# A change to a kernel

A Trainium2 kernel in raw Bass. Each change is traced through the code before it is run; then its result is given, and at the end why.

## The inputs

From the reference program:

~~~python
kernel_name = 'mk_conv_preact_d4_conv_nchw256_r4_1f32fe'
~~~

The reference program's inputs, by name, type and shape:

~~~text
x: float32 [16, 64, 16, 16]
L0_conv_pre_w: float32 [64, 64]
L0_conv_pre_b: float32 [64]
L0_conv_pre_gn_g: float32 [64]
L0_conv_pre_gn_b: float32 [64]
L0_conv_sp_w1: float32 [64, 16]
L0_conv_sp_b1: float32 [16]
L0_conv_sp_w2: float32 [16, 16]
L0_conv_sp_b2: float32 [16]
L0_conv_alpha_w: float32 [16, 24]
L0_conv_alpha_b: float32 [24]
L0_conv_mu_w: float32 [16, 24]
L0_conv_mu_b: float32 [24]
L0_conv_sigma_w: float32 [16, 24]
L0_conv_sigma_b: float32 [24]
L0_conv_mix_w: float32 [16, 24]
L0_conv_mix_b: float32 [24]
L0_conv_gate_w: float32 [16, 4]
L0_conv_gate_b: float32 [4]
L0_conv_post_w: float32 [64, 64]
L0_conv_post_b: float32 [64]
L0_conv_post_gn_g: float32 [64]
L0_conv_post_gn_b: float32 [64]
L1_conv_W_in: float32 [296, 64]
L1_conv_conv_w: float32 [160, 1, 3, 3]
L1_conv_conv_b: float32 [160]
L1_conv_dt_bias: float32 [8]
L1_conv_A_log: float32 [8]
L1_conv_D: float32 [8]
L1_conv_ln_g: float32 [128]
L1_conv_ln_b: float32 [128]
L1_conv_W_out: float32 [64, 128]
L2_conv_Wq: float32 [64, 64]
L2_conv_bq: float32 [64]
L2_conv_Wk: float32 [64, 64]
L2_conv_bk: float32 [64]
L2_conv_Wv: float32 [64, 64]
L2_conv_bv: float32 [64]
L2_conv_Wo: float32 [64, 64]
L2_conv_bo: float32 [64]
L3_conv_weight: float32 [64, 64, 3, 3]
L3_conv_bias: float32 [64]
L3_conv_off_w: float32 [18, 64, 3, 3]
L3_conv_off_b: float32 [18]
L3_conv_mask_w: float32 [9, 64, 3, 3]
L3_conv_mask_b: float32 [9]
~~~

## The kernel

This version passes the check below. Parts that the changes do not touch are left out, as marked.

~~~python
from contextlib import ExitStack
import numpy as np
import concourse.bass as bass
from concourse import mybir
F32 = mybir.dt.float32
BF16 = mybir.dt.bfloat16
ALU = mybir.AluOpType
ACT = mybir.ActivationFunctionType
AX = mybir.AxisListType
B, C, H, W = 16, 64, 16, 16
N = H * W
P = 128
NP = B // 2
# ... lines 14 to 17 left out
HP, WP = H + 2, W + 2
W3 = 3
NH2, HD2 = 8, 8
NQ = B // 4
WEIGHED = (2, 3, 4, 5, 6, 7)
ONES_PAIR = 1.0019378662109375
def ds(start, size):
    return bass.ds(start, size)
def from_turn(n, first):
    return not isinstance(n, int) or n >= first
# ... lines 28 to 36 left out
    def sb(self, name, shape, dt=F32):
        return self.ctx.enter_context(self.nc.sbuf_tensor(f"{self.name}_{name}", shape, dt))
# ... lines 39 to 42 left out
    def sems(self, names):
        return [self.sem(n) for n in names.split()]
class Steps:
    def __init__(self, eng, sem, n=0):
        self.eng, self.sem, self.n = eng, sem, n
    def __call__(self, ins):
        ins.then_inc(self.sem, 1)
        self.n += 1
        self.eng.wait_ge(self.sem, self.n)
    def free(self, ins):
        ins.then_inc(self.sem, 1)
        self.n += 1
    def settle(self):
        self.eng.wait_ge(self.sem, self.n)
class NormSignals:
    def __init__(self, mem):
        self.own, self.stats_ready, self.mean_ready, self.sp_ready, self.spread_ready, self.var_ready, self.sd_ready = (
            mem.sems("norm_own norm_stats norm_mean norm_sp norm_spread norm_var norm_sd"))
        self.norms = self.own_steps = 0
        self.x_bn, self.x_stats = mem.sb("x_bn", [P, NP, 6]), mem.sem("x_stats")
class GroupNorm:
    def __init__(self, mem, signals, name, avg, mean, spread, of_x=0):
        self.signals = signals
# ... lines 66 to 70 left out
        self.d, self.sp, self.var, self.sd, self.scale, self.shift = (
            mem.sb(f"{name}_{n}", [P, NP]) for n in ("d", "sp", "var", "sd", "scale", "shift"))
    def vector(self, dve, source=None, bias=None, gamma=None, beta=None):
        on, turn = self.signals, self.turn
        step = Steps(dve, on.own, on.own_steps)
# ... lines 76 to 104 left out
        on.own_steps = step.n
    def tensor(self, pe):
        on, turn = self.signals, self.turn
# ... lines 108 to 111 left out
    def scalar(self, act):
        on, turn = self.signals, self.turn
        act.wait_ge(on.var_ready, turn)
        act.activation(self.sd[:], self.sp[:], ACT.Sqrt).then_inc(on.sd_ready, 1)
class Weights:
    def __init__(self, m, ins):
        shapes = [
            dict(w_pre=[P, P], avg8=[P, P], l0_vec=[P, 6], w_s1=[P, 32], b_s1=[32, 1], w_s2=[32, P], b_s2=[P, 1],
                 same_group=[P, P], w_par=[P, NPAR], b_par=[P, NPAR], w_post=[P, P]),
# ... lines 121 to 127 stand in the diff
        cw = self.tile["conv_w"] = m.sb("conv_w", [P, 6, DI + 32])
        self.loads[1] += [(cw[C * e:C * e + C, 3 * k:3 * k + 3, :], ins["conv_w"][min(2 * k + e, 2):min(2 * k + e, 2) + 1].broadcast_to([C, 3, DI + 32]))
                          for k, e in ((0, 0), (0, 1), (1, 0), (1, 1))]
# ... lines 131 to 136 left out
    def named(self, names):
        return [self.tile[n] for n in names.split()]
def layer0(nc, ins, signals, weights, x, avg2, stacks):
    with Memory(nc, "L0") as m:
        w_pre, w_post, avg8, same_group, w_s1, w_s2, w_par, b_par, b_s1, b_s2, vec = weights.named(
            "w_pre w_post avg8 same_group w_s1 w_s2 w_par b_par b_s1 b_s2 l0_vec")
        xn, z = m.sb("xn", [P, NP, N]), m.sb("z", [P, NP, N])
# ... lines 144 to 151 left out
        gn_1 = GroupNorm(m, signals, "gn_1", avg8, y2[:, 0, 0:NP], y2[:, 2, 0:NP])
        gn_2 = GroupNorm(m, signals, "gn_2", avg8, y1[:, 0, 0:NP], y1[:, 2, 0:NP])
# ... lines 154 to 162 stand in the diff
        with nc.Block() as block:
            @block.gpsimd
# ... lines 165 to 186 left out
            def _(dve):
# ... lines 188 to 192 left out
                for p in range(NP):
                    dve.tensor_scalar(xn[:, p, :], x[:, p, :], gn_x.scale[:, p:p + 1], gn_x.shift[:, p:p + 1],
                                      ALU.mult, ALU.add).then_inc(xn_ready, 1)
                def y1_pair(p):
                    if p % 2 == 0:
                        dve.wait_ge(y1_ready, p // 2 + 1)
                    return y1[:, p, :]
# ... lines 200 to 206 stand in the diff
                dve.wait_ge(par_ready, 1)
                step(dve.tensor_tensor(par[:], par_ps, b_par[:, :].unsqueeze(1).broadcast_to([P, NP, NPAR]), ALU.add))
# ... lines 209 to 229 left out
                step(dve.tensor_tensor(c0[:], alpha[:], mix[:], ALU.mult))
                step(dve.tensor_tensor(c1[:], alpha[:], c0[:], ALU.subtract))
# ... lines 232 to 237 stand in the diff
                        dve.wait_ge(t_ready, k + 1)
                        for j in range(NB):
                            dve.tensor_scalar(poly[:, q, j, :], z[:, ds(k, 1), :], zc1[:, ds(k, 1), j], zc0[:, ds(k, 1), j],
                                              ALU.mult, ALU.add).then_inc(poly_ready, 1)
# ... lines 242 to 321 left out
def send_stack(eng, e, xpad_ready, stack_in, xpad, stack):
    for g in range(NQ):
        eng.wait_ge(xpad_ready, 2 * g + 2)
        src = xpad[:, 2 * g:2 * g + 2, :]
        dst = stack[:, 4 * g:4 * g + 4, :].rearrange("p (n e) s -> p n e s", e=2)
        eng.dma_start(dst[0:C, :, e, :], src[C * e:C * e + C]).then_inc(stack_in[g], 16)
        eng.dma_start(dst[C:P, :, e, 0:(HP - 1) * WP], src[C * e:C * e + C, :, WP:HP * WP]).then_inc(stack_in[g], 16)
def image(stack, b, n=1):
    return stack[:, ds(b, n), :].rearrange("p n (r c) -> p n r c", c=WP)
def tap(stack, b, g, n=1):
# ... lines 332 to 341 left out
def layer1(nc, ins, signals, weights, x, avg2):
    with Memory(nc, "L1") as m:
        w_in, cw, w_z, w_dt, w_out, w_out2, ident, center, ones, quarter, vec = weights.named(
# ... lines 345 to 347 left out
        xpad, stack = m.sb("xpad", [P, NP, HP * WP]), m.sb("stack", [P, B, HP * WP])
        xs, zs, bc = m.sb("xs", [P, 4, N]), m.sb("zs", [P, 4, N]), m.sb("bc", [P, NQ, N])
# ... lines 350 to 367 stand in the diff
                sp.wait_ge(edge_ready, 2)
                send_stack(sp, 0, xpad_ready, stack_in, xpad, stack)
# ... lines 370 to 375 left out
            def _(dve):
                gn.vector(dve)
                dve.wait_ge(edge_ready, 3)
                for p in range(NP):
                    dst = xpad[:, p, :].rearrange("p (r c) -> p r c", c=WP)[:, 1:1 + H, 1:1 + W]
                    dve.tensor_scalar(dst, x[:, p, :].rearrange("p (r c) -> p r c", c=W), gn.scale[:, p:p + 1], gn.shift[:, p:p + 1],
                                      ALU.mult, ALU.add).then_inc(xpad_ready, 1)
                weights.wait(dve, 1)
                dve.tensor_tensor(w_tap[:], cw[:], w_in[:, :].unsqueeze(1).broadcast_to([P, 6, DI + 32]), ALU.mult).then_inc(tap_ready, 1)
                dve.tensor_scalar(w_g[:], w_out[:], vec[:, 3:4], None, ALU.mult).then_inc(g_ready, 1)
# ... lines 386 to 392 stand in the diff
                dve.sem_inc(dt_v, 1)
                dve.wait_ge(dt_ln, 1)
                step(dve.scalar_tensor_tensor(out=da[:], in0=dt[:], scalar=0.0, in1=da[:], op0=ALU.max, op1=ALU.add))
                step(dve.tensor_scalar(da[:], da[:], a_exp[:], None, ALU.mult))
                dve.sem_inc(dt_v, 1)
                dve.wait_ge(da_tps, 1)
                step(dve.tensor_copy(da_t[:].rearrange("p q h j k -> p (q h j) k"), t_ps[:].rearrange("p a j (e k) -> p (a j e) k", k=32)[:, :, 0:NH1]))
# ... lines 400 to 413 stand in the diff
                    dve.wait_ge(added, q + 1)
                    for h in range(2):
                        dve.bn_stats(signals.x_bn[:, ds(2 * q + h, 1), :].rearrange("p i s -> p (i s)"),
                                     x[:, ds(2 * q + h, 1), :].rearrange("p i s -> p (i s)")).then_inc(signals.x_stats, 1)
# ... lines 418 to 455 left out
            def _(act):
# ... lines 457 to 461 left out
                act.wait_ge(dt_v, 1)
                act.activation(dt_e[:], dt_e[:], ACT.Exp).then_inc(dt_exp, 1)
                act.wait_ge(dt_exp, 1)
                act.wait_ge(act_own, 1)
                act.activation(da[:], dt_e[:], ACT.Ln, bias=1.0).then_inc(dt_ln, 1)
# ... lines 467 to 474 stand in the diff
                    act.activation(xs[:], xs_ps[:], ACT.Silu, bias=vec[:, 0:1]).then_inc(acts_ready, 1)
                    act.wait_ge(conv_ready, 2 * q + 2)
# ... lines 477 to 585 left out
def layer2(nc, ins, signals, weights, x, avg2, stacks):
    SLOTS = 8
# ... lines 588 to 596 left out
    with Memory(nc, "L2") as m:
        w_q, w_k, w_v, ident, w_o, b_v, vec = weights.named("w_q w_k w_v ident w_o b_v l2_vec")
        xn = m.sb("xn", [P, NP, N])
        parts = m.sb("parts", [P, 4, 2, 3, 2 * N], BF16)
# ... lines 601 to 603 left out
        full, rest = (e[:, 4 * k:4 * k + 4].rearrange("p (g s) n -> p g s n", s=2) for k in range(2))
        mx, m_neg, m_parts = m.sb("mx", [P, 2, 2, 8]), m.sb("m_neg", [8, 2, N]), m.sb("m_parts", [8, 2, 2, N], BF16)
        ctx, ctx_r, ctx_n, ctx_c = m.sb("ctx", [P, 2, 2, N]), m.sb("ctx_r", [P, 16]), m.sb("ctx_n", [P, 2, 2, 4 * HD2]), m.sb("ctx_c", [P, P])
        ring, ctx_ps, a_ps = m.ps("ring", [P, 6, 2 * N]), m.ps("ctx_ps", [P, 2 * N]), m.ps("a_ps", [P, 2 * N])
# ... lines 608 to 615 stand in the diff
         ctx_copied, o_ready, o_added, v_x_ready, norm_own, passed) = m.sems(
            "max_ps max_read mx_turned m_read m_hi m_ready m_stacked s_ready e_ready ev_done ctx_ready ctx_turned ctx_normed ctx_back "
            "ctx_copied o_ready o_added v_x_ready norm_own passed")
        def store_parts(eng, g):
            for s in range(2):
                eng.wait_ge(parts_ready, 2 * g + s + 1)
                for b in range(2):
                    dst = scratch[s][g].rearrange("t e d p b n -> b (e d p) t n")[b]
                    eng.dma_start(dst, parts[C * b:C * b + C, g, s]).then_inc(stored[2 * g + s], 16)
        def load_stacks(eng, g, s, slots=(0, 6)):
            eng.wait_ge(stacks.filled, 2 * g + 2)
            eng.wait_ge(stored[2 * g + s], 32)
            for slot, part in list(enumerate(((0, 0, 0, 1, 1, 2), (0, 1, 2, 0, 1, 0))[s]))[slots[0]:slots[1]]:
                src = scratch[s][g, part].rearrange("e d p b n -> (e d) (p b n)")
                dst = (q_st, k_st)[s][slot:P:SLOTS, g]
                eng.dma_start(dst.rearrange("r p b n s -> r (p b n s)"), src).then_inc(stacked[g], 16)
        with nc.Block() as block:
            @block.sync
            def _(sp):
                sp.sem_inc(m_stacked, 128)
                def send_maxima(i, j):
# ... lines 637 to 639 left out
                    for h in range(2):
                        for t in range(2):
                            row = C * h + SLOTS * t + TOP
                            dst = q_st[row:row + 1, ds(i, 1), :, b, j // 2, :].rearrange("t i p s -> t (i p) s")
# ... lines 644 to 682 left out
            def _(dve):
                gn.vector(dve)
# ... lines 685 to 691 stand in the diff
                        if g > 1:
# ... lines 693 to 698 stand in the diff
                                      ring[:, 2 * h:2 * h + 2].rearrange("p a (t c) -> p (a t) c", c=P),
                                      b_v[:, :].unsqueeze(1).broadcast_to([P, 8, P]), ALU.add).then_inc(v_all_ready, 1)
# ... lines 701 to 707 left out
                def normalize(n):
                    dve.wait_ge(ctx_turned, n + 1)
                    if n:
                        dve.wait_ge(ctx_back, n)
                    cols = a_ps[:, :].rearrange("p (g q j k) -> p (g q) j k", g=2, q=2, j=4)
                    dve.reciprocal(ctx_r[:].rearrange("p (a j) -> p a j", j=4), cols[:, :, :, HD2]).then_inc(norm_own, 1)
                    dve.wait_ge(norm_own, n + 1)
                    for q in range(2):
                        dve.tensor_tensor(ctx_n[:, q].rearrange("p g (j d) -> p g j d", d=HD2), cols[:, q::2, :, 0:HD2],
                                                 ctx_r[:].rearrange("p (g q j) -> p g q j", g=2, q=2)[:, :, q, :].unsqueeze(3).broadcast_to([P, 2, 4, HD2]),
                                                 ALU.mult).then_inc(ctx_normed, 1)
                def add(n):
# ... lines 720 to 879 left out
def layer3(nc, ins, signals, weights, x, avg2):
    KK = 9
    TN = KK * N
    TW = KK * C // 3
# ... lines 884 to 1014 stand in the diff
                    u, q = KK * n + t, (n + t) % 2
                    more = n < NP - 1
# ... lines 1017 to 1023 left out
                def add(n):
# ... lines 1025 to 1027 left out
                for n in range(NP):
                    more = n < NP - 1
# ... lines 1030 to 1035 left out
                            add(n - 1)
                add(NP - 1)
            @block.scalar
# ... lines 1039 to 1065 stand in the diff
                    act.activation(parts[:, 1, cut], rest[:, j % 2], ACT.Copy).then_inc(mid_ready, 1)
                def take_cols(v, c):
                    act.wait_ge(col_ready, c + 1)
                    if v > 2:
                        act.wait_ge(s_ready, v)
                    act.activation(cols[:, v % 3], col_ps[:, c % 2], ACT.Copy).then_inc(col_read, 1)
                def take_t(b, c, k):
                    act.wait_ge(col_ready, c + 1)
                    act.activation(t_sb[:, b, k // 3, ds(KK * C + k % 3 * TW, TW)], col_ps[:, c % 2, 0:TW], ACT.Copy).then_inc(col_read, 1)
                def norm(n):
                    act.wait_ge(col_ready, 15 * n - 23)
# ... lines 1077 to 1086 stand in the diff
                    more = n < NP - 1
                    for t in range(KK):
                        c = 8 + 15 * n + col_step(t, more)
# ... lines 1090 to 1096 left out
                        if n < NP - 2 and h < len(hat_steps):
                            hat_step, j = hat_steps[h]
                            hat_step(n // 2 + 1, j)
                        if t == KK - 1 and n < NP - 2:
                            norm(n + 2)
            @block.tensor
# ... lines 1103 to 1109 stand in the diff
                            mm = pe.matmul(off_ps(g)[32 * j:32 * j + 32], w_off[:, k, :], tap(stack, 4 * g + j, k), start=(k == 0), stop=False)
# ... lines 1111 to 1116 stand in the diff
                        pe.wait_ge(first_read, w)
                    if from_turn(c, 2):
                        pe.wait_ge(col_read, c - 1)
                    for e, out in ((0, acc[:, b, N:N + TW]), (1, col_ps[:, c % 2, 0:TW])):
                        rows = slice(C * e, C * e + C)
                        mm = pe.matmul(out, xn[rows, b, k // 3 * P:(k // 3 + 1) * P], w_all[rows, k % 3 * TW:(k % 3 + 1) * TW],
                                       start=True, stop=True)
                        mm.then_inc((first_ready, col_ready)[e], 1)
                def spread_rows(v):
                    n, t = divmod(v, KK)
                    pe.wait_ge(s_ready, v + 1)
                    for h in range(2):
                        mm = pe.matmul(row_ps[:, v % 2, h], sel[0:3 * H, h], hats[0:3 * H, n % 2, :, t * N:(t + 1) * N], start=True, stop=True)
                    mm.then_inc(row_ready, 1)
# ... lines 1131 to 1137 stand in the diff
                def samples(n, b, t):
                    u, q = KK * n + t, (b + t) % 2
                    pe.wait_ge(s_ready, u + 3)
                    if t == 0:
                        pe.wait_ge(added, n + 1)
                        pe.wait_ge(col_read, 15 * n + 7 if n else 6)
                        pe.wait_ge(first_read, 6 * n + 6)
                    for h in range(2):
                        for e in range(2):
                            mm = pe.matmul(acc[C * e:C * e + C, b, 0:N], t_sb[:, b, h, (KK * e + t) * C:(KK * e + t + 1) * C],
# ... lines 1148 to 1161 stand in the diff
                        v, c = KK * n + t, 8 + 15 * n + col_step(t, more)
                        if v + 1 < KK * NP:
# ... lines 1164 to 1175 left out
def program(nc, ins, out, layers=4):
    Memory.semaphores = ExitStack()
    with Memory.semaphores, Memory(nc, "all") as m:
        x, avg2 = m.sb("x", [P, NP, N]), m.sb("avg2", [P, P])
        x_out = m.sem("x_out")
        signals = NormSignals(m)
        weights = Weights(m, ins)
# ... lines 1183 to 1201 left out
def lay_out(a):
# ... lines 1203 to 1242 left out
    w_off = np.zeros((2, C, 2, W3, 32), f)
# ... lines 1244 to 1246 left out
    t["w_all"] = np.tile(a["L3_conv_weight"].transpose(1, 2, 3, 0).reshape(C, -1), (2, 1))
    bias = np.concatenate([a["L3_conv_off_b"][0::2], a["L3_conv_off_b"][1::2], a["L3_conv_mask_b"]])
    t["l3_vec"] = np.stack([np.tile(np.pad(bias, (0, 32 - 27)), 4), -(part % C // 4).astype(f), np.tile(a["L3_conv_bias"], 2)], 1)
    k, r = np.divmod(part, 3)
    col = part[None, :]
# ... lines 1252 to 1257 stand in the diff
    w_grid = np.zeros((P, 32), f)
    w_grid[0, :9], w_grid[1, 9:18], w_grid[2, :18] = 1, 1, np.concatenate([tap_y, tap_x]) - 1
# ... lines 1260 to 1262 left out
def kernel(**inputs):
# ... lines 1264 to 1267 left out
    for name, a in lay_out({k: np.asarray(v) for k, v in inputs.items()}).items():
        a = np.ascontiguousarray(a)
        arrays[f"in_{name}"] = a
        ins[name] = nc.dram_tensor(f"in_{name}", a.shape, mybir.dt.from_np(a.dtype), kind="ExternalInput").ap()
# ... lines 1272 to 1275 left out
~~~

## The check

Each version is built for the chip and then run in the instruction-level simulator with its race detector on. The run must end, and the outputs must be finite and agree with the reference within bounds. A version can fail by a data race, a semaphore race, a deadlock, NaN or inf, wrong values, a read of memory that it has not written, or a refusal by the build. The simulator fills memory that was never written with NaN and refuses most reads of bytes that still belong to an earlier tile.

## Change 1, to the kernel above

~~~diff
--- before.py
+++ after.py
@@ -121,7 +121,7 @@
             dict(w_in=[P, DI + 32], w_z=[P, DI], w_dt=[P, 32], w_out=[P, C], w_out2=[P, P], ident=[P, P], center=[P, P],
                  ones=[P, C], quarter=[P, 4], l1_vec=[P, 7]),
             dict(w_q=[P, P], w_k=[P, P], w_v=[P, P], w_o=[P, 2, C], b_v=[P, P], l2_vec=[P, 3]),
-            dict(w_off=[P, 6, 32], w_all=[P, W3 * W3 * C], sel=[P, 3, P], grid=[P, N], w_grid=[P, 32], l3_vec=[P, 3])]
+            dict(w_off=[P, 6, 32], w_all=[P, W3 * W3 * C], sel=[P, 3, P], grid=[P, N], w_grid=[P, 32], to_places=[P, 6, P + C], l3_vec=[P, 3])]
         self.loaded = m.sems("loaded0 loaded1 loaded2 loaded3")
         self.tile = {name: m.sb(name, shape) for layer in shapes for name, shape in layer.items()}
         self.loads = [[(self.tile[name][:], ins[name]) for name in layer] for layer in shapes]
@@ -154,9 +154,9 @@
         s1, s2 = y2[0:32, 4, 0:NP], y2[:, 6, 0:NP]
         par_ps = y2[:, 4, 0:NP * NPAR].rearrange("p (n k) -> p n k", n=NP)
         avg_in, *x_in = m.sems("avg_in x_in0 x_in1")
-        (own, xn_ready, y1_ready, norm1_ready, z_ready, s1_ready, h1_ready, s2_ready, h2_ready, h2_w_ready,
+        (xn_ready, y1_ready, norm1_ready, z_ready, s1_ready, h1_ready, s2_ready, h2_ready, h2_w_ready,
          par_ready, exp_in, exp_out, coef_ready) = m.sems(
-            "own xn_ready y1_ready norm1_ready z_ready s1_ready h1_ready s2_ready h2_ready h2_w_ready "
+            "xn_ready y1_ready norm1_ready z_ready s1_ready h1_ready s2_ready h2_ready h2_w_ready "
             "par_ready exp_in exp_out coef_ready")
         (uu_ready, e_ready, poly_ready, t_ready, t_used, norm2_ready, out_ready, added, odd_added) = m.sems(
             "uu_ready e_ready poly_ready t_ready t_used norm2_ready out_ready added odd_added")
@@ -200,7 +200,7 @@
                 weights.wait(dve, 0)
                 gn_1.vector(dve, y1_pair, vec[:, 0:1], vec[:, 1:2], vec[:, 2:3])
                 dve.sem_inc(norm1_ready, 1)
-                step = Steps(dve, own)
+                step = Steps(dve, signals.own, signals.own_steps)
                 dve.wait_ge(h2_ready, 1)
                 dve.tensor_tensor(h2_w[:], w_par[:, :].unsqueeze(1).broadcast_to([P, NP, NPAR]),
                                   h2[:, :].unsqueeze(2).broadcast_to([P, NP, NPAR]), ALU.mult).then_inc(h2_w_ready, 1)
@@ -232,6 +232,7 @@
                 step(dve.tensor_tensor(zc1[:], c1[:], inv[:], ALU.mult))
                 step(dve.tensor_tensor(zc0[:], c1[:], minus_mu[:], ALU.mult))
                 step(dve.tensor_tensor(zc0[:], zc0[:], c0[:], ALU.add))
+                signals.own_steps = step.n
                 with dve.Fori(0, NP // 2) as i:
                     for q in range(2):
                         k = 2 * i + q
@@ -350,18 +351,18 @@
         b_t, bt_all, da_t, v = m.sb("b_t", [P, 2, 4, 32]), m.sb("bt_all", [P, NQ, 2, 4, DS1]), m.sb("da_t", [P, NQ, 2, 4, NH1]), m.sb("v", [P, 2, 4, DI])
         kv, y, sq = m.sb("kv", [P, 4, DI]), m.sb("y", [P, 4, N]), m.sb("sq", [P, 4, N])
         dt, dt_e, da = zs, y, sq
-        o, var, sd = m.sb("o", [P, 2, N]), m.sb("var", [P, 2, N]), m.sb("sd", [P, 2, N])
+        o, var, lnvar, sd = (m.sb(n, [P, 2, N]) for n in ("o", "var", "lnvar", "sd"))
         xs_ps, z_ps, bc_ps = m.ps("xs_ps", [P, 4, N]), m.ps("z_ps", [P, 4, N]), m.ps("bc_ps", [P, NP])
         t_ps, k_ps = m.ps("t_ps", [P, 2, 4, DI]), m.ps("k_ps", [P, 2, N])
         gn = GroupNorm(m, signals, "gn", avg2, k_ps[:, 0, 0:NP], bc_ps[:], of_x=2)
         t_y = t_ps[:, :, :, :].rearrange("p h j d -> p (h j d)").rearrange("p (j n) -> p j n", n=N)
-        (own, edge_ready, xpad_ready, tap_ready, g_ready, cen_ps, cen_ready, dt_ps, dt_v, dt_exp, dt_ln, act_own, da_tps, bc_conv, bc_ready) = m.sems(
-            "own edge_ready xpad_ready tap_ready g_ready cen_ps cen_ready dt_ps dt_v dt_exp dt_ln act_own da_tps bc_conv bc_ready")
+        (edge_ready, xpad_ready, tap_ready, g_ready, cen_ps, cen_ready, dt_ps, dt_v, dt_exp, dt_ln, act_own, da_tps, bc_conv, bc_ready) = m.sems(
+            "edge_ready xpad_ready tap_ready g_ready cen_ps cen_ready dt_ps dt_v dt_exp dt_ln act_own da_tps bc_conv bc_ready")
         stack_in = m.sems("stack_in0 stack_in1 stack_in2 stack_in3")
         (conv_ready, acts_ready, bt_ready, xt_ready, bt_copied, v_ready, kv_ps, kv_ready, y_ps, y_own, y_ready, cen_y, sq_ready, o_ready,
          var_ready, o_copied) = m.sems(
             "conv_ready acts_ready bt_ready xt_ready bt_copied v_ready kv_ps kv_ready y_ps y_own y_ready cen_y sq_ready o_ready var_ready o_copied")
-        added, scaled, sd_ready = m.sems("added scaled sd_ready")
+        added, scaled, sd_ready, ln_ready = m.sems("added scaled sd_ready ln_ready")
         with nc.Block() as block:
             @block.sync
             def _(sp):
@@ -386,7 +387,7 @@
                 dve.wait_ge(cen_ps, 2)
                 dve.tensor_copy(w_cen[:], k_ps[:, 0, 0:C]).then_inc(cen_ready, 1)
                 dve.tensor_copy(b_out[:], k_ps[:, 0, C:C + 1]).then_inc(cen_ready, 1)
-                step = Steps(dve, own)
+                step = Steps(dve, signals.own, signals.own_steps)
                 dve.wait_ge(dt_ps, 16)
                 step(dve.tensor_scalar(dt[:], t_y, vec[:, 5:6], None, ALU.add))
                 step(dve.scalar_tensor_tensor(out=dt_e[:], in0=dt[:], scalar=-1.0, in1=dt[:], op0=ALU.mult, op1=ALU.min))
@@ -400,14 +401,13 @@
                 dve.wait_ge(bt_ready, 1)
                 step(dve.tensor_copy(bt_all[:].rearrange("p q h j k -> p (q h j) k"),
                                      z_ps[:].rearrange("p q (h j k) -> p (q h j) k", h=2, k=32)[:, :, 0:DS1]))
+                signals.own_steps = step.n
                 dve.sem_inc(y_ready, 2)
                 dve.sem_inc(o_copied, 2)
                 def over_deviation(q):
                     dve.wait_ge(sd_ready, q + 1)
-                    dve.reciprocal(sd[:], sd[:]).then_inc(scaled, 1)
-                    dve.wait_ge(scaled, 2 * q + 1)
                     dve.tensor_tensor(sd[:], o[:], sd[:], ALU.mult).then_inc(scaled, 1)
-                    dve.wait_ge(scaled, 2 * q + 2)
+                    dve.wait_ge(scaled, q + 1)
                 def add(q):
                     x_quad = x[:, ds(2 * q, 2), :]
                     dve.scalar_tensor_tensor(out=x_quad, in0=sd[:], scalar=b_out[:], in1=x_quad, op0=ALU.add, op1=ALU.add).then_inc(added, 1)
@@ -467,8 +467,11 @@
                 act.wait_ge(bc_conv, 1)
                 act.activation(bc[:], z_ps[:], ACT.Silu, bias=vec[:, 1:2]).then_inc(bc_ready, 1)
                 def deviation(q):
+                    act.preload_act_table_set("natural_log_exp_and_others")
                     act.wait_ge(o_copied, 2 * q + 4)
-                    act.activation(sd[:], var[:], ACT.Sqrt).then_inc(sd_ready, 1)
+                    act.activation(lnvar[:], var[:], ACT.Ln).then_inc(ln_ready, 1)
+                    act.wait_ge(ln_ready, q + 1)
+                    act.activation(sd[:], lnvar[:], ACT.Exp, scale=-0.5).then_inc(sd_ready, 1)
                 def quad(q, first):
                     act.wait_ge(conv_ready, 2 * q + 1)
                     act.wait_ge(y_ready, 2 * q + 2)
@@ -608,8 +611,8 @@
         k_bank = lambda g: [ring[:, 4], ring[:, 5], ctx_ps[:], a_ps[:]][g]
         gn = GroupNorm(m, signals, "gn", avg2, a_ps[:, 0:NP], ctx_ps[:, 0:NP], of_x=3)
         scratch = [nc.dram_tensor(f"L2_{n}_parts", (NQ, 3, 2, HD2, 4, 2, 2 * N), BF16, kind="Internal").ap() for n in "qk"]
-        (own, xn_ready, q_ps_ready, k_ps_ready, full_ready, hi_ready, mid_ready, parts_ready, v_ps_ready, v_all_ready,
-         pool_own) = m.sems("own xn_ready q_ps_ready k_ps_ready full_ready hi_ready mid_ready parts_ready v_ps_ready v_all_ready pool_own")
+        (xn_ready, q_ps_ready, k_ps_ready, full_ready, hi_ready, mid_ready, parts_ready, v_ps_ready, v_all_ready,
+         pool_own) = m.sems("xn_ready q_ps_ready k_ps_ready full_ready hi_ready mid_ready parts_ready v_ps_ready v_all_ready pool_own")
         stored = m.sems(" ".join(f"stored_{s}{g}" for g in range(NQ) for s in "qk"))
         stacked = m.sems("stacked0 stacked1 stacked2 stacked3")
         (max_ps, max_read, mx_turned, m_read, m_hi, m_ready, m_stacked, s_ready, e_ready, ev_done, ctx_ready, ctx_turned, ctx_normed, ctx_back,
@@ -685,7 +688,7 @@
                 for p in range(NP):
                     dve.tensor_scalar(xn[:, p, :], x[:, p, :], gn.scale[:, p:p + 1], gn.shift[:, p:p + 1],
                                       ALU.mult, ALU.add).then_inc(xn_ready, 1)
-                step = Steps(dve, own)
+                step = Steps(dve, signals.own, signals.own_steps)
                 for g in range(NQ):
                     for s in range(2):
                         dve.wait_ge(hi_ready, 2 * g + s + 1)
@@ -693,6 +696,7 @@
                             dve.wait_ge(parts_ready, 2 * g + s - 3)
                         step(dve.tensor_tensor(rest[:, g % 2, s], full[:, g % 2, s], parts[:, g, s, 0], ALU.subtract))
                         dve.tensor_copy(parts[:, g, s, 1], rest[:, g % 2, s]).then_inc(mid_ready, 1)
+                signals.own_steps = step.n
                 for h in range(2):
                     dve.wait_ge(v_ps_ready, h + 1)
                     dve.tensor_tensor(v_all[:, 4 * h:4 * h + 4].rearrange("p n t e c -> p (n t) (e c)"),
@@ -884,131 +888,163 @@
     CH = 4
     THIRD = TN // 3
     with Memory(nc, "L3") as m:
-        w_off, w_all, sel_f, grid, w_grid, vec = weights.named("w_off w_all sel grid w_grid l3_vec")
+        w_off, w_all, sel_f, grid, w_grid, to_places, vec = weights.named("w_off w_all sel grid w_grid to_places l3_vec")
         sel = m.sb("sel", [P, 3, P], BF16)
         xpad, stack = m.sb("xpad", [P, NP, HP * WP]), m.sb("stack", [P, B, HP * WP])
         off, sig = m.sb("off", [P, NQ, N]), m.sb("sig", [P, NQ, N])
-        hat, mask = m.sb("hat", [P, TN]), m.sb("mask", [C, TN])
+        hat, mask = m.sb("hat", [P, 2, TN]), m.sb("mask", [C, 2, TN])
         rest, parts = m.sb("rest", [P, 2, THIRD]), m.sb("parts", [P, 3, TN], BF16)
         hats = m.sb("hats", [P, 2, 2, TN], BF16)
         xn, t_sb = m.sb("xn", [P, 2, N]), m.sb("t_sb", [P, 2, 2, 2 * KK * C])
         cols, s = m.sb("cols", [P, 3, 2 * N]), m.sb("s", [P, 2, 2, 2 * N])
         row_ps, col_ps, acc = m.ps("row_ps", [P, 2, 2, 2 * N]), m.ps("col_ps", [P, 2, 2 * N]), m.ps("acc", [P, 2, 2 * N])
-        off_ps = lambda g: row_ps[:, g // 2, g % 2, 0:N]
+        off_ps = lambda g: row_ps[:, (0, 0, 1, 1)[g], (0, 0, 0, 1)[g], 0:N]
+        pos_ps = row_ps[:, 1].rearrange("p h n -> p (h n)")[:, 0:THIRD]
+        mask_ps = (row_ps[0:C, 0, 1, 0:2 * N], acc[0:C, 1, 0:N])
         gn = GroupNorm(m, signals, "gn", avg2, acc[:, 0, 0:NP], acc[:, 1, 0:NP], of_x=4)
         off_dram = nc.dram_tensor("L3_offsets", (B, 3 * KK, N), F32, kind="Internal").ap()
         (edge_ready, xpad_ready, sel_ready, off_conv, off_ready, off_stored, dist_ready, hat_ready, masked, hi_ready,
-         rest_ready, mid_ready, parts_ready, mask_stored) = m.sems(
+         rest_ready, mid_ready, parts_ready, later_stored) = m.sems(
             "edge_ready xpad_ready sel_ready off_conv off_ready off_stored dist_ready hat_ready masked hi_ready "
-            "rest_ready mid_ready parts_ready mask_stored")
+            "rest_ready mid_ready parts_ready later_stored")
         stack_in = m.sems("stack_in0 stack_in1 stack_in2 stack_in3")
         hat_in, mask_in = m.sems("hat_in0 hat_in1 hat_in2"), m.sems("mask_in0 mask_in1 mask_in2")
         hats_in = m.sems("hats_in0 hats_in1")
-        (xn_ready, row_ready, col_ready, col_read, s_ready, s_used, added, first_ready, first_read) = m.sems(
-            "xn_ready row_ready col_ready col_read s_ready s_used added first_ready first_read")
+        (xn_ready, row_ready, col_ready, col_read, s_ready, s_used, added, first_ready, first_read, pos_spread, mask_spread) = m.sems(
+            "xn_ready row_ready col_ready col_read s_ready s_used added first_ready first_read pos_spread mask_spread")
+        by_place = off_dram.rearrange("(g j) r n -> j r g n", j=4)
+        def store_offsets(eng, quads, stored):
+            for j in range(4):
+                eng.dma_start(by_place[j, 0:2 * KK, quads], off[32 * j:32 * j + 2 * KK, quads]).then_inc(stored, 16)
+        def store_masks(eng, quads, stored):
+            for j in range(4):
+                eng.dma_start(by_place[j, 2 * KK:, quads], sig[32 * j + 2 * KK:32 * j + 3 * KK, quads]).then_inc(stored, 16)
+        def load_positions(eng, c, j):
+            taps = slice(KK * j // 3, KK * (j + 1) // 3)
+            for k in range(2):
+                src = off_dram[ds(CH * c, CH), KK * k:KK * k + KK][:, taps].rearrange("u r n -> u (r n)").unsqueeze(0).broadcast_to([H, CH, THIRD])
+                eng.dma_start(hat[C * k:C * k + C, c % 2, THIRD * j:THIRD * j + THIRD], src).then_inc(hat_in[j], 16)
+        def load_masks(eng, c, j):
+            taps = slice(KK * j // 3, KK * (j + 1) // 3)
+            src = off_dram[ds(CH * c, CH), 2 * KK:][:, taps].rearrange("u r n -> u (r n)").unsqueeze(0).broadcast_to([H, CH, THIRD])
+            eng.dma_start(mask[:, c % 2, THIRD * j:THIRD * j + THIRD], src).then_inc(mask_in[j], 16)
+        def send_half(eng, g, e):
+            src = xpad[:, 2 * g:2 * g + 2, :]
+            dst = stack[:, 4 * g:4 * g + 4, :].rearrange("p (n e) s -> p n e s", e=2)
+            eng.dma_start(dst[0:C, :, e, :], src[C * e:C * e + C]).then_inc(stack_in[g], 16)
+            eng.dma_start(dst[C:P, :, e, 0:(HP - 1) * WP], src[C * e:C * e + C, :, WP:HP * WP]).then_inc(stack_in[g], 16)
+        def send_group(eng, g):
+            eng.wait_ge(xpad_ready, 2 * g + 2)
+            for e in range(2):
+                send_half(eng, g, e)
         def hat_split(eng):
             def weigh_hat(c, j):
                 cut = slice(THIRD * j, THIRD * j + THIRD)
                 eng.wait_ge(hat_ready, 3 * c + j + 1)
-                eng.wait_ge(mask_in[j], 16 * c + 16)
-                eng.tensor_tensor(hat[0:C, cut], hat[0:C, cut], mask[:, cut], ALU.mult).then_inc(masked, 1)
+                if c == 0 and j < 2:
+                    eng.wait_ge(mask_spread, j + 1)
+                    low, high = slice(THIRD * j, THIRD * j + 2 * N), slice(THIRD * j + 2 * N, THIRD * j + THIRD)
+                    eng.tensor_tensor(hat[0:C, 0, low], hat[0:C, 0, low], mask_ps[0], ALU.mult)
+                    eng.tensor_tensor(hat[0:C, 0, high], hat[0:C, 0, high], mask_ps[1], ALU.mult).then_inc(masked, 1)
+                else:
+                    eng.wait_ge(mask_in[j], 16 * c + (16 if j == 2 else 0))
+                    eng.tensor_tensor(hat[0:C, c % 2, cut], hat[0:C, c % 2, cut], mask[:, c % 2, cut], ALU.mult).then_inc(masked, 1)
             def take_rest(c, j):
                 cut = slice(THIRD * j, THIRD * j + THIRD)
                 if from_turn(3 * c + j, 2):
                     eng.wait_ge(parts_ready, 3 * c + j - 1)
                 eng.wait_ge(hi_ready, 3 * c + j + 1)
-                eng.tensor_tensor(rest[:, j % 2], hat[:, cut], parts[:, 0, cut], ALU.subtract).then_inc(rest_ready, 1)
+                eng.tensor_tensor(rest[:, j % 2], hat[:, c % 2, cut], parts[:, 0, cut], ALU.subtract).then_inc(rest_ready, 1)
             def take_last(c, j):
                 cut = slice(THIRD * j, THIRD * j + THIRD)
                 eng.wait_ge(mid_ready, 3 * c + j + 1)
                 eng.tensor_tensor(parts[:, 2, cut], rest[:, j % 2], parts[:, 1, cut], ALU.subtract).then_inc(parts_ready, 1)
-            return ((weigh_hat, 0), (weigh_hat, 1), (take_rest, 0), (weigh_hat, 2), (take_rest, 1), (take_last, 0),
-                    (take_rest, 2), (take_last, 1), (take_last, 2))
+            return ((weigh_hat, 0), (take_rest, 0), (weigh_hat, 1), (take_last, 0), (take_rest, 1), (take_last, 1),
+                    (weigh_hat, 2), (take_rest, 2), (take_last, 2))
         with nc.Block() as block:
             @block.sync
             def _(sp):
                 sp.wait_ge(edge_ready, 2)
-                send_stack(sp, 0, xpad_ready, stack_in, xpad, stack)
-                by_place = off_dram.rearrange("(g j) r n -> j r g n", j=4)
-                def store_offsets(quads):
-                    for j in range(4):
-                        sp.dma_start(by_place[j, 0:2 * KK, quads], off[32 * j:32 * j + 2 * KK, quads]).then_inc(off_stored, 16)
-                def store_masks(quads):
-                    for j in range(4):
-                        sp.dma_start(by_place[j, 2 * KK:, quads], sig[32 * j + 2 * KK:32 * j + 3 * KK, quads]).then_inc(mask_stored, 16)
-                def load_positions(c, j):
-                    taps = slice(KK * j // 3, KK * (j + 1) // 3)
-                    for k in range(2):
-                        src = off_dram[ds(CH * c, CH), KK * k:KK * k + KK][:, taps].rearrange("u r n -> u (r n)").unsqueeze(0).broadcast_to([H, CH, THIRD])
-                        sp.dma_start(hat[C * k:C * k + C, THIRD * j:THIRD * j + THIRD], src).then_inc(hat_in[j], 16)
-                def load_masks(c, j):
-                    taps = slice(KK * j // 3, KK * (j + 1) // 3)
-                    src = off_dram[ds(CH * c, CH), 2 * KK:][:, taps].rearrange("u r n -> u (r n)").unsqueeze(0).broadcast_to([H, CH, THIRD])
-                    sp.dma_start(mask[:, THIRD * j:THIRD * j + THIRD], src).then_inc(mask_in[j], 16)
-                def send_hats(b):
+                sp.wait_ge(xpad_ready, 2)
+                send_half(sp, 0, 0)
+                send_group(sp, 2)
+                def send_hats(b, taps=slice(0, TN)):
                     for k in range(2):
                         for e in range(2):
                             first = C * k + 2 * b + e
-                            sp.dma_start(hats[C * k:C * k + 3 * H, b, e, :], parts[first:C * k + C:CH]).then_inc(hats_in[b], 16)
-                def next_chunk(i, more):
-                    sp.wait_ge(parts_ready, 3 * i + 6)
+                            sp.dma_start(hats[C * k:C * k + 3 * H, b, e, taps], parts[first:C * k + C:CH, :, taps]).then_inc(hats_in[b], 16)
+                def next_chunk(c):
+                    sp.wait_ge(parts_ready, 3 * c + 3)
                     for b in range(2):
-                        sp.wait_ge(s_used, KK * (2 * i + b) + 10)
+                        sp.wait_ge(s_used, KK * (2 * (c - 1) + b) + 10)
                         send_hats(b)
-                        if more and b == 0:
+                        if c < B // CH - 1 and b == 0:
                             for j in range(3):
-                                load_positions(i + 2, j)
-                                load_masks(i + 2, j)
+                                load_positions(sp, c + 1, j)
+                                load_masks(sp, c + 1, j)
                 sp.wait_ge(off_ready, 1)
-                store_offsets(slice(0, 1))
+                store_offsets(sp, slice(0, 1), off_stored)
                 sp.wait_ge(off_ready, 2)
-                store_masks(slice(0, 1))
-                sp.wait_ge(off_stored, 64)
-                load_positions(0, 0)
-                sp.wait_ge(mask_stored, 64)
-                load_masks(0, 0)
-                for j in range(1, 3):
-                    load_positions(0, j)
-                    load_masks(0, j)
-                sp.wait_ge(off_ready, 2 * NQ)
-                store_offsets(slice(1, NQ))
-                store_masks(slice(1, NQ))
+                store_masks(sp, slice(0, 1), off_stored)
+                sp.wait_ge(off_stored, 128)
+                load_positions(sp, 0, 2)
+                load_masks(sp, 0, 2)
+                sp.wait_ge(parts_ready, 2)
+                send_hats(0, slice(0, 2 * THIRD))
+                sp.wait_ge(later_stored, 128)
+                for j in range(3):
+                    load_positions(sp, 1, j)
+                    load_masks(sp, 1, j)
                 sp.wait_ge(parts_ready, 3)
-                send_hats(0)
+                sp.wait_ge(hats_in[0], 64)
+                send_hats(0, slice(2 * THIRD, TN))
                 send_hats(1)
-                sp.wait_ge(off_stored, 128)
-                sp.wait_ge(mask_stored, 128)
-                for j in range(3):
-                    load_positions(1, j)
-                    load_masks(1, j)
-                with sp.Fori(0, B // CH - 2) as i:
-                    next_chunk(i, True)
-                next_chunk(B // CH - 2, False)
+                sp.wait_ge(later_stored, 256)
+                for c in range(1, B // CH):
+                    next_chunk(c)
             @block.gpsimd
             def _(pool):
                 pad_stack(pool, edge_ready, xpad, stack)
-                with pool.Fori(1, B // CH) as c:
+                pool.wait_ge(edge_ready, 2)
+                send_group(pool, 1)
+                send_group(pool, 3)
+                pool.wait_ge(off_ready, 3)
+                store_offsets(pool, slice(1, 2), later_stored)
+                pool.wait_ge(off_ready, 4)
+                store_masks(pool, slice(1, 2), later_stored)
+                pool.wait_ge(off_ready, 2 * NQ)
+                pool.wait_ge(later_stored, 128)
+                store_offsets(pool, slice(2, NQ), later_stored)
+                store_masks(pool, slice(2, NQ), later_stored)
+                for c in range(1, B // CH):
                     for hat_step, j in hat_split(pool):
                         hat_step(c, j)
             @block.vector
             def _(dve):
                 gn.vector(dve)
+                def normalize(n):
+                    dve.tensor_scalar(xn[:, n, :], x[:, n, :], gn.scale[:, n:n + 1], gn.shift[:, n:n + 1], ALU.mult, ALU.add).then_inc(xn_ready, 1)
                 dve.wait_ge(edge_ready, 2)
                 for p in range(NP):
                     dst = xpad[:, p, :].rearrange("p (r c) -> p r c", c=WP)[:, 1:1 + H, 1:1 + W]
                     dve.tensor_scalar(dst, x[:, p, :].rearrange("p (r c) -> p r c", c=W), gn.scale[:, p:p + 1], gn.shift[:, p:p + 1],
                                       ALU.mult, ALU.add).then_inc(xpad_ready, 1)
+                    if p == 1:
+                        normalize(0)
+                normalize(1)
                 weights.wait(dve, 3)
                 dve.tensor_copy(sel[:], sel_f[:]).then_inc(sel_ready, 1)
-                for n in range(2):
-                    dve.tensor_scalar(xn[:, n, :], x[:, n, :], gn.scale[:, n:n + 1], gn.shift[:, n:n + 1], ALU.mult, ALU.add).then_inc(xn_ready, 1)
                 def take_first_image(b, w, k):
                     dve.wait_ge(first_ready, w + 1)
                     dve.tensor_copy(t_sb[:, b, k // 3, ds(k % 3 * TW, TW)], acc[:, b, N:N + TW]).then_inc(first_read, 1)
-                for hat_step, j in hat_split(dve):
+                for k in range(4):
+                    take_first_image(0, k, k)
+                for step, (hat_step, j) in enumerate(hat_split(dve)):
                     hat_step(0, j)
-                for k in range(6):
-                    take_first_image(0, k, k)
+                    if step == 1:
+                        take_first_image(0, 4, 4)
+                    if step == 6:
+                        take_first_image(0, 5, 5)
                 dve.sem_inc(s_ready, 2)
                 dve.sem_inc(added, 2)
                 def sample(n, t):
@@ -1039,27 +1075,34 @@
             def _(act):
                 gn.scalar(act)
                 act.wait_ge(edge_ready, 2)
-                send_stack(act, 1, xpad_ready, stack_in, xpad, stack)
+                act.wait_ge(xpad_ready, 2)
+                send_half(act, 0, 1)
+                act.preload_act_table_set("sigmoid_and_others")
                 weights.wait(act, 3)
-                for g in range(NQ):
+                def take_offsets(g):
                     act.wait_ge(off_conv, g + 1)
                     act.activation(off[:, g], off_ps(g), ACT.Identity, bias=vec[:, 0:1]).then_inc(off_ready, 1)
                     act.activation(sig[:, g], off_ps(g), ACT.Sigmoid, bias=vec[:, 0:1]).then_inc(off_ready, 1)
                 def take_distance(c, j):
                     cut = slice(THIRD * j, THIRD * j + THIRD)
-                    act.wait_ge(hat_in[j], 32 * c + 32)
-                    act.activation(hat[:, cut], hat[:, cut], ACT.Abs, bias=vec[:, 1:2]).then_inc(dist_ready, 1)
+                    if c == 0 and j < 2:
+                        act.wait_ge(pos_spread, j + 1)
+                        positions = pos_ps
+                    else:
+                        act.wait_ge(hat_in[j], 32 * c + (32 if j == 2 else 0))
+                        positions = hat[:, c % 2, cut]
+                    act.activation(hat[:, c % 2, cut], positions, ACT.Abs, bias=vec[:, 1:2]).then_inc(dist_ready, 1)
                 def make_hat(c, j):
                     cut = slice(THIRD * j, THIRD * j + THIRD)
                     act.wait_ge(dist_ready, 3 * c + j + 1)
-                    act.activation(hat[:, cut], hat[:, cut], ACT.Relu, bias=1.0, scale=-1.0).then_inc(hat_ready, 1)
+                    act.activation(hat[:, c % 2, cut], hat[:, c % 2, cut], ACT.Relu, bias=1.0, scale=-1.0).then_inc(hat_ready, 1)
                 def take_first(c, j):
                     cut = slice(THIRD * j, THIRD * j + THIRD)
                     act.wait_ge(masked, 3 * c + j + 1)
-                    if from_turn(c, 1):
-                        for b in range(2):
-                            act.wait_ge(hats_in[b], 64 * c)
-                    act.activation(parts[:, 0, cut], hat[:, cut], ACT.Copy).then_inc(hi_ready, 1)
+                    if c:
+                        act.wait_ge(hats_in[0], 64 * c + 64)
+                        act.wait_ge(hats_in[1], 64 * c)
+                    act.activation(parts[:, 0, cut], hat[:, c % 2, cut], ACT.Copy).then_inc(hi_ready, 1)
                 def take_second(c, j):
                     cut = slice(THIRD * j, THIRD * j + THIRD)
                     act.wait_ge(rest_ready, 3 * c + j + 1)
@@ -1077,10 +1120,22 @@
                     act.activation(xn[:, n % 2, :], x[:, n, :], ACT.Identity, scale=gn.scale[:, n:n + 1], bias=gn.shift[:, n:n + 1]).then_inc(xn_ready, 1)
                 hat_steps = ((take_distance, 0), (make_hat, 0), (take_distance, 1), (make_hat, 1), (take_first, 0), (take_distance, 2),
                              (make_hat, 2), (take_first, 1), (take_second, 0), (take_first, 2), (take_second, 1), (take_second, 2))
-                for hat_step, j in hat_steps:
+                for k in range(4):
+                    take_t(0, k, k)
+                take_offsets(0)
+                for hat_step, j in ((take_distance, 0), (make_hat, 0), (take_distance, 1), (take_first, 0), (make_hat, 1)):
                     hat_step(0, j)
-                for k in range(6):
-                    take_t(0, k, k)
+                take_t(0, 4, 4)
+                for hat_step, j in ((take_second, 0), (take_first, 1)):
+                    hat_step(0, j)
+                take_offsets(1)
+                for hat_step, j in ((take_second, 1), (take_distance, 2), (make_hat, 2)):
+                    hat_step(0, j)
+                take_offsets(2)
+                take_first(0, 2)
+                take_t(0, 5, 5)
+                take_second(0, 2)
+                take_offsets(3)
                 for t in range(2):
                     take_cols(t, 6 + t)
                 for n in range(NP):
@@ -1103,7 +1158,7 @@
             def _(pe):
                 gn.tensor(pe)
                 weights.wait(pe, 3)
-                for g in range(NQ):
+                def conv_offsets(g):
                     pe.wait_ge(stack_in[g], 64)
                     for k in range(6):
                         for j in range(4):
@@ -1111,6 +1166,14 @@
                     for j in range(4):
                         mm = pe.matmul(off_ps(g)[32 * j:32 * j + 32], w_grid[:], grid[:], start=False, stop=True)
                     mm.then_inc(off_conv, 1)
+                def spread_positions(j):
+                    for t in range(3):
+                        mm = pe.matmul(pos_ps[:, t * N:(t + 1) * N], to_places[:, 3 * j + t, 0:P], off[:, 0], start=True, stop=True)
+                    mm.then_inc(pos_spread, 1)
+                def spread_masks(j):
+                    for t in range(3):
+                        mm = pe.matmul(mask_ps[t // 2][:, t % 2 * N:t % 2 * N + N], to_places[:, 3 * j + t, P:], sig[:, 0], start=True, stop=True)
+                    mm.then_inc(mask_spread, 1)
                 pe.sem_inc(s_used, 2)
                 def weigh(b, w, c, k):
                     if from_turn(w, 1):
@@ -1131,7 +1194,9 @@
                 def spread_cols(v, c):
                     n, t = divmod(v, KK)
                     if t == 0 and n:
-                        pe.wait_ge(hats_in[n % 2], 64 * (n // 2 + 1))
+                        pe.wait_ge(hats_in[n % 2], 64 * (n // 2 + (1 if n % 2 else 2)))
+                    if v == 6:
+                        pe.wait_ge(hats_in[0], 128)
                     pe.wait_ge(col_read, c - 1)
                     pe.matmul(col_ps[:, c % 2], sel[C:C + 3 * H, 2], hats[C:C + 3 * H, n % 2, :, t * N:(t + 1) * N],
                               start=True, stop=True).then_inc(col_ready, 1)
@@ -1148,14 +1213,31 @@
                                            s[:, q, h, e * N:(e + 1) * N], start=(t == 0 and h == 0), stop=(t == KK - 1 and h == 1))
                     mm.then_inc(s_used, 1)
                 pe.wait_ge(xn_ready, 1)
-                for k in range(6):
+                for k in range(4):
                     weigh(0, k, k, k)
-                pe.wait_ge(off_ready, 2 * NQ)
+                conv_offsets(0)
+                weigh(0, 4, 4, 4)
+                pe.wait_ge(off_ready, 1)
+                spread_positions(0)
+                pe.wait_ge(off_ready, 2)
+                spread_masks(0)
+                pe.wait_ge(dist_ready, 1)
+                spread_positions(1)
+                pe.wait_ge(masked, 1)
+                spread_masks(1)
+                conv_offsets(1)
+                pe.wait_ge(dist_ready, 2)
+                conv_offsets(2)
+                weigh(0, 5, 5, 5)
+                conv_offsets(3)
+                pe.wait_ge(off_ready, 4)
+                pe.wait_ge(masked, 2)
                 pe.wait_ge(sel_ready, 1)
                 pe.wait_ge(hats_in[0], 64)
                 spread_cols(0, 6)
                 spread_rows(0)
                 spread_cols(1, 7)
+                pe.wait_ge(off_ready, 2 * NQ)
                 for n in range(NP):
                     more = n < NP - 1
                     for t in range(KK):
@@ -1252,6 +1334,12 @@
     rows = [(part[:, None] < 48) & (k[:, None] == 8 * h + col // W) for h in range(2)]
     k = (part - 64) // 3
     t["sel"] = np.stack(rows + [(part[:, None] >= 64) & (part[:, None] < 112) & (k[:, None] == col % W)], 1).astype(f)
+    to_places = np.zeros((P, 6, P + C), f)
+    for tap_at in range(6):
+        for u in range(4):
+            for kind, first in enumerate((0, C, P)):
+                to_places[32 * u + 9 * kind + tap_at, tap_at, first + u:first + C:4] = 1
+    t["to_places"] = to_places
     tap_y, tap_x = np.divmod(np.arange(9), 3)
     pos_y, pos_x = np.divmod(np.arange(N), W)
     t["grid"] = np.concatenate([np.stack([pos_y, pos_x, np.ones(N)]), np.zeros((P - 3, N))]).astype(f)
~~~

### Trace

1. Hunks in order.
- Weights: `to_places=[P, 6, P + C]`, 4608 B per partition.
- L0, L1, L2: local `own` becomes `signals.own`, with `own_steps` stored back.
- L1: `lnvar` (2048 B) and `ln_ready` are added. `over_deviation` loses its reciprocal, and `scaled` counts one per q. `deviation` becomes Ln then Exp.
- L3 buffers: `hat` and `mask` are doubled; `off_ps` is remapped; `pos_ps`, `mask_ps`, `later_stored`, `pos_spread` and `mask_spread` are new; `hat_split` is reordered.
- SP, Pool, DVE, ACT and PE programs of L3 are rearranged for chunk 0. `hats_in[0]` gets two sends for chunk 0.
- `lay_out` builds `to_places`.

2. Shared `own`. `Steps(dve, signals.own, signals.own_steps)` is built after `gn_1.vector(...)`, whose last line is `on.own_steps = step.n`. L0 stores the count back before the Fori, so a later `vector` call starts from the right value. L1 and L2 store it after their last printed step. The counts agree.

3. L1 deviation. `lnvar` is written with `ln_ready` 1 per q, and ACT waits `q + 1` before the Exp. exp(-0.5 ln v) is 1/sqrt(v), and `over_deviation` now multiplies. `scaled` reaches q+1 at the wait. Any other wait on `scaled` stands in left-out lines, so nothing is claimed there.

4. Space. L3 buffers: xpad 10368, stack 20736, off+sig 8192, hat+mask 36864, rest 6144, parts 13824, hats 18432, xn 2048, t_sb 18432, cols 6144, s 8192, sel 768, together 150144 B. x and small norm tiles add about 9 KB. The exact weight total cannot be formed, but the visible tables are of the order of 20 to 30 KB, against roughly 208 KiB usable. No refusal shows.

5. PSUM reuse in chunk 0. `off_ps(0)` and `off_ps(1)` share `row_ps[:, 0, 0]`; PE waits `off_ready` 2 before `conv_offsets(1)`. `pos_ps` covers `row_ps[:, 1]` columns 0:768; the third matmul starts at 512, exactly at a bank edge, so each output stays in one bank. `conv_offsets(2)` and `(3)` rewrite those banks after `pe.wait_ge(dist_ready, 2)`, and `spread_positions(1)` follows `dist_ready` 1. `mask_ps` is rewritten after `masked` 1. `acc[0:C, 1, 0:N]` is another bank than the `acc[:, 0, N:...]` used by `weigh(0, ...)`. PE operands are SBUF, and DVE reads one PSUM input per `tensor_tensor`, both legal.

6. Does chunk 0 progress? DVE: weigh0, rest0, first image 4, weigh1, last0, rest1, last1, weigh2, first image 5, rest2, last2. ACT: dist0, hat0, dist1, first0, hat1, take_t 4, second0, first1, offsets 1, second1, dist2, hat2, offsets 2, first2, take_t 5, second2. last1 waits `mid_ready` 2, given by second1, which ACT issues before first2. So `weigh_hat(0, 2)`, coming after last1, is reached. PE needs `first_read` 5 for `weigh(0, 5, 5, 5)`, given by image 4. Chunk 0 completes.

7. Loads of chunk 1. SP issues `load_positions(sp, 0, 2)`, then waits `parts_ready` 2 and `later_stored` 128, then `load_positions(sp, 1, j)` on the same `hat_in[2]`. ACT's `take_distance(0, 2)` waits `hat_in[2]` 32. Does anything place the second load after that wait? `parts_ready` 2 comes from last1, which depends on second1, before take_distance(0, 2). `later_stored` 128 depends on `off_ready` 4, also earlier. Nothing on SP waits `hat_in[2]`. The Trainium skill's DMA page says two DMAs in flight on one semaphore can fill each other's count. DVE's wait `mask_in[2]` 16 for chunk 0 has the same shape. That is a possible semaphore race, depending on what the detector takes as queue order.

8. Counts of hats. Chunk 0 gives `hats_in[0]` 64, then after `sp.wait_ge(hats_in[0], 64)` another 64; chunk c ends at 64(c+2). For n=2, PE waits 64·3=192, and for n=3 `hats_in[1]` 128. `take_first(1, ...)` waits 128 and 64. These agree. Taps 0 to 5 fill the first two thirds, and `if v == 6` waits 128.

9. Chunk 1. Pool runs `hat_split` with c=1: weigh0, rest0, weigh1, last0, rest1, last1, weigh2, rest2, last2. ACT runs the unchanged `hat_steps` through `hat_step(n // 2 + 1, j)`: dist0, hat0, dist1, hat1, first0, dist2, hat2, first1, second0, first2, second1, second2.
- Pool weigh0: `masked` 4. ACT first0: `hi_ready` 4. Pool rest0: `rest_ready` 4. Pool weigh1: `masked` 5.
- Pool last0 waits `mid_ready` 4. ACT first1 (`masked` 5 met) gives `hi_ready` 5; second0 gives `mid_ready` 4. last0 gives `parts_ready` 4.
- Pool rest1 waits `parts_ready` 3 and `hi_ready` 5, both met: `rest_ready` 5.
- Pool last1 waits `mid_ready` 3·1+1+1 = 5. Only `take_second(1, 1)` brings it from 4 to 5.
- ACT's next step is `take_first(1, 2)`: `act.wait_ge(masked, 3 * c + j + 1)` = 6. Only `weigh_hat(1, 2)` gives 6, and Pool issues it after last1.
Does another engine raise `masked` or `mid_ready`? DVE runs `hat_split` only for c=0, and both counts there stop at 3. PE raises neither.

10. Might the left-out lines defining `h` reorder the ACT steps? The printed use is `hat_steps[h]` with `h < len(hat_steps)`, and the tuple keeps (take_first, 2) before (take_second, 1). The old split put (weigh_hat, 2) fourth, ahead of every take_last, so that order met this tuple. The new one was matched only to the hand-written chunk 0 list, which puts second1 earlier. Pool and ACT therefore wait on each other; then ACT stops, `take_cols` stops, and PE and DVE starve.

11. Last chunks would hit the same cycle but are not reached. `to_places` rows 32u+9·kind+tap match the rows of `off` and `sig`, and columns first+u step 4 match the place layout 4·h+u.

12. Weighing. The cycle at c=1 (`mid_ready` 5 against `masked` 6) is certain on every schedule. The `hat_in[2]`/`mask_in[2]` ambiguity is possible and lies earlier in time, so it is the main rival. The forecast is a hang in layer 3.

Verdict before the run: it deadlocks (chance of passing: 3 in 100).

### Result

The version failed with a semaphore race.

~~~text
SemaphoreRace: SP (I-4391) increments semaphore 239:L3_hat_in2 from 32 to 48 and is not ordered after Activation (I-5074)'s wait for it >= 32, which can be met by SP (I-4376) (incremented it to 16), SP (I-4377) (incremented it to 32) and also by SP (I-4377) (incremented it to 32) and this update: on hardware the wait may pass after either.
~~~

## Why change 1 failed

Another version passed the same check. Against the failing version:

~~~diff
--- before.py
+++ after.py
@@ -937,7 +937,7 @@
             eng.wait_ge(xpad_ready, 2 * g + 2)
             for e in range(2):
                 send_half(eng, g, e)
-        def hat_split(eng):
+        def hat_split(eng, first=False):
             def weigh_hat(c, j):
                 cut = slice(THIRD * j, THIRD * j + THIRD)
                 eng.wait_ge(hat_ready, 3 * c + j + 1)
@@ -959,8 +959,11 @@
                 cut = slice(THIRD * j, THIRD * j + THIRD)
                 eng.wait_ge(mid_ready, 3 * c + j + 1)
                 eng.tensor_tensor(parts[:, 2, cut], rest[:, j % 2], parts[:, 1, cut], ALU.subtract).then_inc(parts_ready, 1)
-            return ((weigh_hat, 0), (take_rest, 0), (weigh_hat, 1), (take_last, 0), (take_rest, 1), (take_last, 1),
-                    (weigh_hat, 2), (take_rest, 2), (take_last, 2))
+            if first:
+                return ((weigh_hat, 0), (take_rest, 0), (weigh_hat, 1), (take_last, 0), (take_rest, 1), (take_last, 1),
+                        (weigh_hat, 2), (take_rest, 2), (take_last, 2))
+            return ((weigh_hat, 0), (weigh_hat, 1), (take_rest, 0), (weigh_hat, 2), (take_rest, 1), (take_last, 0),
+                    (take_rest, 2), (take_last, 1), (take_last, 2))
         with nc.Block() as block:
             @block.sync
             def _(sp):
@@ -992,6 +995,8 @@
                 sp.wait_ge(parts_ready, 2)
                 send_hats(0, slice(0, 2 * THIRD))
                 sp.wait_ge(later_stored, 128)
+                sp.wait_ge(hat_in[2], 32)
+                sp.wait_ge(mask_in[2], 16)
                 for j in range(3):
                     load_positions(sp, 1, j)
                     load_masks(sp, 1, j)
@@ -1039,7 +1044,7 @@
                     dve.tensor_copy(t_sb[:, b, k // 3, ds(k % 3 * TW, TW)], acc[:, b, N:N + TW]).then_inc(first_read, 1)
                 for k in range(4):
                     take_first_image(0, k, k)
-                for step, (hat_step, j) in enumerate(hat_split(dve)):
+                for step, (hat_step, j) in enumerate(hat_split(dve, first=True)):
                     hat_step(0, j)
                     if step == 1:
                         take_first_image(0, 4, 4)
~~~

The message names SP and Activation on `hat_in[2]`. `load_positions(sp, 0, 2)` issues two DMAs, I-4376 and I-4377, which raise it to 16 and 32. ACT's `take_distance(0, 2)` waits for 32. SP then passes `sp.wait_ge(parts_ready, 2)` and `sp.wait_ge(later_stored, 128)` and issues chunk 1's loads, which add 16 to the same semaphore (I-4391, 32 to 48).

Neither wait depends on the chunk 0 loads or on ACT's wait: `parts_ready` 2 comes from j = 0 and 1, which use `pos_ps`, and `later_stored` from other DMAs. Increments of a later DMA could therefore help satisfy the wait for 32. Before the change, `parts_ready` 3 preceded chunk 1's loads, and it depends on `take_distance(0, 2)` having passed.

The repair adds `sp.wait_ge(hat_in[2], 32)` and `sp.wait_ge(mask_in[2], 16)`. The first full count then comes only from chunk 0's DMAs, which is a cure. The mask pair has the same shape but is not named by the message.

The deciding rule is in the message and in the Trainium skill's DMA page: two DMAs in flight on one semaphore can fill each other's count, and stale data from this was seen on trn2. A chip could read unlanded positions; how often is not run.

The trace in hindsight. Step 7 found the reported race but left it "possible", "depending on what the detector takes as queue order". Step 12 then ranked it below the hang. It left open that SP's queue order might stand in for the missing wait, and gave more weight to the hang because that holds on every schedule. The check is on missing order, and step 7 itself had written "Nothing on SP waits `hat_in[2]`". The DMA page also says that completion on an issuing engine is not FIFO, so SP's issue order could not close it. SP's loads come before the cycle at c=1, so this fault is met first.

The cycle of steps 9 and 10 holds on recount: Pool's last1 needs `mid_ready` 5, while ACT's first2 needs `masked` 6 before second1. No run shows it, since the race ended this one. The passing version does not have it: the default order of `hat_split` again puts `(weigh_hat, 2)` ahead of every `take_last`, and only DVE's chunk 0 uses `first=True`.

To carry over. When a change moves a later DMA on a reused semaphore ahead of the wait that used to prove the earlier ones were consumed, check that the issuing engine still waits, directly or through a dependency, for the earlier full count. Rank a missing order by where it is met, not by how likely the timing looks.
